# A change to a kernel

A Trainium2 kernel in raw Bass. Each change is traced through the code before it is run; then its result is given, and at the end why.

## The inputs

From the reference program:

~~~python
kernel_name = 'mk_rec_standalone_d1_rec_r8_ede5ce'
_drawn_inputs = setup_inputs
def setup_inputs(seed: int=0):
    np.random.seed(seed)
    _w = jnp.asarray
    def _rec_inputs():
        import jax
        import jax.numpy as jnp
        _rk = jax.random.key(seed)
        r_mask = jax.random.randint(jax.random.fold_in(_rk, 1), (512, 200), 0, 2, jnp.int32)
        return r_mask
    r_mask = _rec_inputs()
    def _L0_rec_setup():
        import jax, jax.numpy as jnp
        import numpy as np
        B, S, D = (512, 200, 64)
        POS_DIM = 2
        H1, H2 = (80, 40)
        NEG_INF = -1000000000.0
        key = jax.random.key(seed)
        ks = jax.random.split(key, 12)
        scale = lambda fan_in: 1.0 / np.sqrt(fan_in)
        return {'sequence_emb': jax.random.normal(ks[0], (B, S, D), dtype=jnp.float32), 'target_emb': jax.random.normal(ks[1], (B, D), dtype=jnp.float32), 'mask': jax.random.randint(ks[2], (B, S), 0, 2, dtype=jnp.int32), 'pos_emb': jax.random.normal(ks[3], (S, POS_DIM), dtype=jnp.float32) * 0.02, 'proj_w': jax.random.normal(ks[4], (D + POS_DIM, D), dtype=jnp.float32) * scale(D + POS_DIM), 'proj_b': jnp.zeros((D,), dtype=jnp.float32), 'w1': jax.random.normal(ks[5], (4 * D, H1), dtype=jnp.float32) * scale(4 * D), 'b1': jnp.zeros((H1,), dtype=jnp.float32), 'w2': jax.random.normal(ks[6], (H1, H2), dtype=jnp.float32) * scale(H1), 'b2': jnp.zeros((H2,), dtype=jnp.float32), 'w3': jax.random.normal(ks[7], (H2, 1), dtype=jnp.float32) * scale(H2), 'b3': jnp.zeros((1,), dtype=jnp.float32)}
    _L0_rec_all = _L0_rec_setup()
    _L0_rec_in = {k: v for k, v in _L0_rec_all.items() if k in ('sequence_emb', 'target_emb', 'pos_emb', 'proj_w', 'proj_b', 'w1', 'b1', 'w2', 'b2', 'w3', 'b3')}
    del _L0_rec_all
    return {'r_mask': r_mask, 'L0_rec_sequence_emb': _L0_rec_in['sequence_emb'], 'L0_rec_target_emb': _L0_rec_in['target_emb'], 'L0_rec_pos_emb': _L0_rec_in['pos_emb'], 'L0_rec_proj_w': _L0_rec_in['proj_w'], 'L0_rec_proj_b': _L0_rec_in['proj_b'], 'L0_rec_w1': _L0_rec_in['w1'], 'L0_rec_b1': _L0_rec_in['b1'], 'L0_rec_w2': _L0_rec_in['w2'], 'L0_rec_b2': _L0_rec_in['b2'], 'L0_rec_w3': _L0_rec_in['w3'], 'L0_rec_b3': _L0_rec_in['b3']}
def setup_inputs(seed=0):
    import zlib
    import numpy as np
    out = dict(_drawn_inputs(seed))
    spreads = {'L0_rec_proj_b': (0.0, 2.0), 'L0_rec_b1': (0.0, 2.0), 'L0_rec_b2': (0.0, 2.0)}
    factors = {'L0_rec_pos_emb': 64.0}
    for name, (base, spread) in spreads.items():
        noise = np.random.default_rng([zlib.crc32(name.encode()), seed]).standard_normal(out[name].shape)
        drawn = base * np.exp(spread * noise) if base else spread * noise
        out[name] = jnp.asarray(drawn.astype(out[name].dtype))
    for name, factor in factors.items():
        out[name] = (out[name] * factor).astype(out[name].dtype)
    return out
~~~

## The kernel

This version passes the check below. Lines that stand in the diff are not repeated here, as marked.

~~~python
import concourse.bass as bass
from concourse import mybir
from contextlib import ExitStack
def din_attention_program(nc, r_mask, seq, target, pos_emb, proj_w, proj_b, w1, b1, w2, b2, w3, b3, out):
    fp32 = mybir.dt.float32
    i32 = mybir.dt.int32
    ALU = mybir.AluOpType
    ACT = mybir.ActivationFunctionType
    AX = mybir.AxisListType
    B, S, D = seq.shape
    H1, H2 = w2.shape
    POS = pos_emb.shape[1]
    P = 128
    Q = B // P
    NP = S // 2
    NQ = S // 4
# ... lines 17 to 57 stand in the diff
            return ctx.enter_context(nc.psum_tensor(name, [P, n], fp32))
# ... lines 59 to 64 stand in the diff
        proj_t2 = sb("proj_t2", [D, 2, D])
        proj_p2 = sb("proj_p2", [POS, 2, D])
        proj_b2 = sb("proj_b2", [P, 1])
        w1_sb = sb("w1_sb", [P, 4, H1])
        w1a, w1b, w1c, w1d = (w1_sb[:, n, :] for n in range(4))
# ... lines 70 to 105 stand in the diff
        E = [sb(f"E{r}", [P, Q, BLK + 1]) for r in range(2)]
        mix = sb("mix", [P, Q, BLK, D + 1])
# ... lines 108 to 119 stand in the diff
        s_small = sem("first_biases_loaded")
        s_w2 = sem("w2_loaded")
        s_late = sem("w3_and_biases_loaded")
        s_mask = sem("mask_loaded")
        s_zero = sem("columns_cleared")
        s_set = sem("gpsimd_setup")
# ... lines 126 to 133 stand in the diff
        s_za = sem("targets_added_first_units")
        s_zb = sem("targets_added_last_units")
        s_ha = sem("hidden1_first_units_done")
        s_hb = sem("hidden1_last_units_done")
        s_l2 = sem("layer2_done")
        s_g = sem("hidden2_done")
        s_l3 = sem("layer3_done")
        s_rows = sem("rows_copied")
        s_st = sem("scores_transposed")
        s_fill = sem("scores_preset")
        s_soft = sem("softmax_step")
        s_exp = sem("exp_done")
        s_mix = sem("block_read")
        s_tree = sem("sum_step")
        s_sum = sem("block_summed")
# ... lines 149 to 185 stand in the diff
            sp.wait_ge(s_fin, 2)
            sp.dma_start(out_v, result[:, :, :]).then_inc(s_out, 16)
            sp.wait_ge(s_out, 16)
        @block.scalar
        def _(act):
# ... lines 191 to 250 stand in the diff
            pe.wait_ge(s_set, 2)
            for q in range(Q):
                last = nc.tensor.transpose(pA[0:D, q * P:(q + 1) * P], tgt_sb[:, q, :], ident[:, :])
            last.then_inc(s_pset, 1)
            pe.wait_ge(s_proj, 16 * N_PROJ)
# ... lines 256 to 393 stand in the diff
            steps = 1
            for c in range(NBLK):
# ... lines 396 to 401 stand in the diff
                    pool.wait_ge(s_sum, c)
                if c + 2 < NBLK:
                    nc.gpsimd.memset(masked[c % 2][:, :, 1:BLK + 1], NEG_INF).then_inc(s_fill, 1)
                nc.gpsimd.tensor_tensor(mix[:, :, 0:n, 0:D], seq_sb[c % RING][:, :, 0:n, :],
                                        e[:, :, 1:n + 1].unsqueeze(3).to_broadcast([P, Q, n, D]), ALU.mult)\
                  .then_inc(s_mix, 1)
                nc.gpsimd.tensor_copy(mix[:, :, 0:n, D], e[:, :, 1:n + 1]).then_inc(s_tree, 1)
                nc.gpsimd.tensor_tensor(acc[:, :, :], acc[:, :, :], e[:, :, 0:1].to_broadcast([P, Q, D + 1]), ALU.mult)\
                  .then_inc(s_tree, 1)
                steps += 2
                pool.wait_ge(s_mix, c + 1)
                while n > 1:
                    n //= 2
                    pool.wait_ge(s_tree, steps)
                    nc.gpsimd.tensor_tensor(mix[:, :, 0:n, :], mix[:, :, 0:n, :], mix[:, :, n:2 * n, :], ALU.add)\
                      .then_inc(s_tree, 1)
                    steps += 1
                pool.wait_ge(s_tree, steps)
                nc.gpsimd.tensor_tensor(acc[:, :, :], acc[:, :, :], mix[:, :, 0, :], ALU.add).then_inc(s_sum, 1)
# ... lines 421 to 444 stand in the diff
                half = slice(h * D, (h + 1) * D)
                nc.vector.tensor_tensor(wB[half, 0, h, :], w1_sb[half, 1, HALF:H1], w1_sb[half, 2, HALF:H1],
                                        ALU.subtract)
                nc.vector.tensor_copy(wB[half, 1, h, :], w1_sb[half, 3, HALF:H1])
# ... lines 449 to 491 stand in the diff
                    dve.wait_ge(s_mask, 16)
                nc.vector.copy_predicated(
                    masked[c % 2][:, :, 1:n + 1].rearrange("p q (j x) -> p q j x", j=NT),
                    mask_i[:, :, c * BLK:c * BLK + n].rearrange("p q (j x) -> p q j x", j=NT),
                    scores).then_inc(s_soft, 1)
                dve.wait_ge(s_soft, SOFT * c + 1)
                nc.vector.tensor_reduce(new_max, masked[c % 2][:, :, 0:n + 1], AX.X, ALU.max).then_inc(s_soft, 1)
                dve.wait_ge(s_soft, SOFT * c + 2)
                if c >= 2:
                    dve.wait_ge(s_exp, c - 1)
# ... lines 502 to 534 stand in the diff
            nc.vector.tensor_tensor(result[:, :, :], acc[:, :, 0:D], inv[:, :, :].to_broadcast([P, Q, D]), ALU.mult)\
              .then_inc(s_fin, 1)
_INS = ['r_mask', 'L0_rec_sequence_emb', 'L0_rec_target_emb', 'L0_rec_pos_emb', 'L0_rec_proj_w', 'L0_rec_proj_b',
        'L0_rec_w1', 'L0_rec_b1', 'L0_rec_w2', 'L0_rec_b2', 'L0_rec_w3', 'L0_rec_b3']
def kernel(**inputs):
    import numpy as _np
    import concourse.bacc as _bacc
    from concourse import mybir as _mybir
    from concourse.bass_utils import run_bass_kernel_spmd as _run
    nc = _bacc.Bacc("TRN2", target_bir_lowering=False, num_devices=1)
    arrays, args = {}, []
    for name in _INS:
        a = _np.ascontiguousarray(inputs[name])
        arrays[f"in_{name}"] = a
        args.append(nc.dram_tensor(f"in_{name}", a.shape, _mybir.dt.from_np(a.dtype), kind="ExternalInput").ap())
    b, _, d = inputs['L0_rec_sequence_emb'].shape
    out = nc.dram_tensor("out_dram", (b, d), _mybir.dt.float32, kind="ExternalOutput").ap()
    din_attention_program(nc, *args, out)
    r = _run(nc, [arrays], core_ids=[0])
    return r.results[0]["out_dram"]
~~~

## The check

Each version is built for the chip and then run in the instruction-level simulator with its race detector on. The run must end, and the outputs must be finite and agree with the reference within bounds. A version can fail by a data race, a semaphore race, a deadlock, NaN or inf, wrong values, a read of memory that it has not written, or a refusal by the build. The simulator fills memory that was never written with NaN and refuses most reads of bytes that still belong to an earlier tile.

## Change 1, to the kernel above

~~~diff
--- before.py
+++ after.py
@@ -17,41 +17,34 @@
     NGRP = S // 8
     BLK = 16
     NBLK = -(-S // BLK)
-    PPB = BLK // 2
     TILE = 32
     NT = P // TILE
-    PPT = PPB // NT
+    PPT = BLK // 2 // NT
+    SQ = B // TILE
     HALF = 64
     HB = H1 - HALF
     NEG_INF = -1000000000.0
     LOWEST = -3.0e38
-    NX, NZA, NZB, NG, RING = 8, 4, 2, 2, 4
-    FIRST = 4
-    L1_LAG, HID_LAG = 1, 1
-    L1B_LAG, ZB_LAG, HB_LAG, L2_LAG, G_LAG = 1, 2, 2, 2, 3
-    L3_LAG, ROWS_LAG, ST_LAG, SOFT_LAG, EXP_LAG = 3, 4, 4, 4, 4
-    END = NQ + 4
+    NX, NZA, NZB, NG, RING, SQRING = 8, 4, 2, 12, 2, 4
     def steps_of(c):
         return min(BLK, S - c * BLK)
     def pairs_of(c):
         return steps_of(c) // 2
     def last_pair(c):
         return (c * BLK + steps_of(c)) // 2 - 1
-    def group_ending(u):
-        return u // 2 if 0 <= u < NQ and u % 2 == 1 else None
     def block_of_last_group(g):
         c = g * 8 // BLK
         return c if 0 <= g < NGRP and 4 * g + 3 == last_pair(c) else None
-    def block_ending(u):
-        g = group_ending(u)
-        return None if g is None else block_of_last_group(g)
-    seq_v = seq.rearrange("(p q) s d -> p q s d", q=Q)
-    mask_v = r_mask.rearrange("(p q) s -> p q s", q=Q)
-    tgt_v = target.rearrange("(p q) d -> p q d", q=Q)
-    out_v = out.rearrange("(p q) d -> p q d", q=Q)
+    L2_LAG, L3_LAG, ST_LAG = 1, 2, 3
+    END = NGRP + ST_LAG
+    seq_v = seq.rearrange("(q p) s d -> p q s d", p=P)
+    seq_sq = seq.rearrange("(r k) (m i) (h d) -> i h r k m d", r=TILE, i=2, h=2)
+    mask_v = r_mask.rearrange("(q p) s -> p q s", p=P)
+    tgt_v = target.rearrange("(q p) d -> p q d", p=P)
+    out_v = out.rearrange("(q p) d -> p q d", p=P)
     ctx = ExitStack()
     with ctx:
-        ctx.enter_context(nc.allow_non_contiguous_dma(reason="a few small vectors and the transposed position table"))
+        ctx.enter_context(nc.allow_non_contiguous_dma(reason="squares of 32 features, small vectors, the position table"))
         def sb(name, shape, dt=fp32):
             return ctx.enter_context(nc.sbuf_tensor(name, shape, dt))
         def ps(name, n=512):
@@ -59,6 +52,7 @@
         def sem(name):
             return ctx.enter_context(nc.semaphore(name))
         seq_sb = [sb(f"seq_sb{r}", [P, Q, BLK, D]) for r in range(RING)]
+        squares = [sb(f"squares{r}", [P, SQ, 4, TILE]) for r in range(SQRING)]
         mask_i = sb("mask_i", [P, Q, S], i32)
         tgt_sb = sb("tgt_sb", [P, Q, D])
         pos_t = sb("pos_t", [POS, S])
@@ -70,36 +64,38 @@
         b1_a = sb("b1_a", [1, 2, HALF])
         b1_b = sb("b1_b", [1, 8, HB])
         w2_raw = sb("w2_raw", [H1, H2])
+        w2_two = sb("w2_two", [P, H2])
         b2_2 = sb("b2_2", [P, 1])
         w3_2 = sb("w3_2", [P, 1])
         b3_sb = sb("b3_sb", [P, 1])
         ident = sb("ident", [P, P])
         ones = sb("ones", [P, 1])
-        ones_row = sb("ones_row", [1, 512])
+        first_act = sb("first_act", [P, 1])
         w_seq = sb("w_seq", [P, H1])
         wB = sb("wB", [P, 3, 2, HB])
-        w_tgtA = sb("w_tgtA", [D, 2, HALF])
-        w_tgtB = sb("w_tgtB", [D, 8, HB])
+        w_tgt2 = sb("w_tgt2", [P, P])
         tgt_t = sb("tgt_t", [D, 512])
         T2 = sb("T2", [P, 512])
         P_t = sb("P_t", [D, S])
         P_pair = sb("P_pair", [P, NP])
         UA = sb("UA", [P, 512])
         UB = sb("UB", [P, 512])
+        b1_2 = sb("b1_2", [P, 2])
         VA = sb("VA", [P, S])
         VB = sb("VB", [P, NGRP])
         w2s = sb("w2s", [H1, 2, HALF])
-        w2AB = sb("w2AB", [P, 3, HALF])
-        w2A = w2AB[:, 0, :]
-        w2B = w2AB[:, 1:3, :].rearrange("k a m -> k (a m)")
+        w2A = sb("w2A", [P, HALF])
+        w2B = sb("w2B", [P, 2, HALF])
+        repeat = sb("repeat", [H1, 8, HB])
+        parity = sb("parity", [P, 2, 1])
         w3s = sb("w3s", [P, PPT, TILE])
         bias2 = sb("bias2", [P, 1])
         bias3 = sb("bias3", [P, 1])
-        X1 = [sb(f"X1_{r}", [P, 512]) for r in range(NX)]
+        X1 = [sb(f"X1_{r}", [P, 4, 512]) for r in range(NX // 4)]
         X2 = [sb(f"X2_{r}", [P, 512]) for r in range(NX)]
         HidA = [sb(f"HidA{r}", [P, 2, 512]) for r in range(NZA)]
         HidB = [sb(f"HidB{r}", [P, 512]) for r in range(NZB)]
-        G = [[sb(f"G{r}_{m}", [P, 512]) for m in range(PPB)] for r in range(NG)]
+        G = [sb(f"G{r}", [P, 512]) for r in range(NG)]
         rows = sb("rows", [P, 512])
         masked = [sb(f"masked{r}", [P, Q, BLK + 1]) for r in range(2)]
         shifted = [sb(f"shifted{r}", [P, Q, BLK + 1]) for r in range(2)]
@@ -108,12 +104,13 @@
         acc = sb("acc", [P, Q, D + 1])
         inv = sb("inv", [P, Q, 1])
         result = sb("result", [P, Q, D])
-        pTr = [ps(f"pTr{i}") for i in range(2)]
         pA = ps("pA", 1024)
+        pL3, pST = pA[:, 0:512], pA[:, 512:1024]
+        pB = ps("pB")
+        pT = ps("pT")
         pL2 = [ps(f"pL2{i}") for i in range(4)]
-        pB, pL3, pST = pL2[0], pL2[1], pL2[2]
         s_seq = [sem(f"seq_loaded{r}") for r in range(RING)]
-        s_seq0 = sem("first_steps_loaded")
+        s_sq = [sem(f"squares_loaded{r}") for r in range(SQRING)]
         s_tgt = sem("target_loaded")
         s_proj = sem("projection_loaded")
         s_w1 = sem("w1_loaded")
@@ -126,8 +123,7 @@
         s_pset = sem("tensor_setup")
         s_vset = sem("vector_setup")
         s_aset = sem("scalar_setup")
-        s_tr = sem("pair_transposed")
-        s_x1 = sem("pair_copied")
+        s_x1 = sem("quad_transposed")
         s_x2 = sem("products_written")
         s_l1a = sem("layer1_first_units_done")
         s_l1b = sem("layer1_last_units_done")
@@ -149,37 +145,46 @@
         s_fin = sem("final_step")
         s_out = sem("output_stored")
         SOFT = 4
-        TGT_T, P_SET, W_SET, V_SET, W2_SET, W3_SET, UA_SET, UB_SET, BIAS_SET = range(1, 10)
-        TGT_TR, P_MM, T_MM, V_MM, UA_MM, UB_MM, SUM2_MM, SUM3_MM = range(1, 9)
-        N_PROJ, N_W1, N_SMALL, N_LATE = 3, 2, 2, 15
+        TGT_T, P_SET, W_SET, B1_SET, V_SET, W2_SET, W3_SET, U_SET, BIAS_SET = range(1, 10)
+        TGT_TR, P_MM, T_MM, B1_MM, V_MM, U_MM, W2_MM, SUM_MM = range(1, 9)
+        N_PROJ, N_W1, N_SMALL, N_W2, N_LATE = 3, 2, 4, 3, 5
         block = ctx.enter_context(nc.Block())
+        def load_squares(queue, g, j):
+            i, h = divmod(j, 2)
+            queue.dma_start(squares[g % SQRING][j * TILE:(j + 1) * TILE, :, :, :],
+                            seq_sq[i, h, :, :, 4 * g:4 * g + 4, :]).then_inc(s_sq[g % SQRING], 16)
         @block.sync
         def _(sp):
             sp.dma_start(tgt_sb[:, :, :], tgt_v).then_inc(s_tgt, 16)
             sp.dma_start(proj_t2[:, :, :], proj_w[0:D, :].unsqueeze(1).to_broadcast([D, 2, D])).then_inc(s_proj, 16)
+            for j in range(2):
+                load_squares(sp, 0, j)
             sp.dma_start(w1_sb[0:D, :, :], w1.rearrange("(n d) h -> d n h", d=D)).then_inc(s_w1, 16)
             for h in range(2):
                 sp.dma_start(proj_b2[h * D:(h + 1) * D, :], proj_b.rearrange("(d a) -> d a", a=1))\
                   .then_inc(s_small, 16)
-            b1_row = b1.rearrange("(a h) -> a h", a=1)
-            sp.dma_start(b1_a[:, :, :], b1_row[:, 0:HALF].unsqueeze(1).to_broadcast([1, 2, HALF])).then_inc(s_w2, 16)
-            sp.dma_start(b1_b[:, :, :], b1_row[:, HALF:H1].unsqueeze(1).to_broadcast([1, 8, HB])).then_inc(s_w2, 16)
-            sp.dma_start(seq_sb[0][:, :, FIRST:BLK, :], seq_v[:, :, FIRST:BLK, :]).then_inc(s_seq[0], 16)
-            sp.dma_start(w2_raw[:, :], w2).then_inc(s_w2, 16)
+            for j in range(4):
+                load_squares(sp, 1, j)
             sp.wait_ge(s_zero, 1)
-            for h in range(2):
-                sp.dma_start(w2AB[h * HALF:(h + 1) * HALF, 0, 0:H2], w2[0:HALF, :]).then_inc(s_late, 16)
-                for j in range(4):
-                    at = 32 * j + HB * h
-                    sp.dma_start(w2AB[at:at + HB, 1 + h, 0:H2], w2[HALF:H1, :]).then_inc(s_late, 16)
             for h in range(2):
                 sp.dma_start(b2_2[h * HALF:h * HALF + H2, :], b2.rearrange("(h a) -> h a", a=1)).then_inc(s_late, 16)
                 sp.dma_start(w3_2[h * HALF:h * HALF + H2, :], w3).then_inc(s_late, 16)
             sp.dma_start(b3_sb[:, :], b3.rearrange("(a b) -> a b", a=1).to_broadcast([P, 1])).then_inc(s_late, 16)
-            sp.dma_start(mask_i[:, :, :], mask_v).then_inc(s_mask, 16)
-            for c in range(1, NBLK):
-                if c >= RING:
-                    sp.wait_ge(s_mix, c - RING + 1)
+            for g in range(2, NGRP):
+                if g >= SQRING:
+                    sp.wait_ge(s_x1, 2 * (g - SQRING) + 2)
+                for j in range(4):
+                    load_squares(sp, g, j)
+                if g == 2:
+                    sp.dma_start(mask_i[:, :, :], mask_v).then_inc(s_mask, 16)
+                if g % 2 == 1:
+                    c = (g - 3) // 2
+                    if c >= RING:
+                        sp.wait_ge(s_mix, c - RING + 1)
+                    sp.dma_start(seq_sb[c % RING][:, :, :, :], seq_v[:, :, c * BLK:(c + 1) * BLK, :])\
+                      .then_inc(s_seq[c % RING], 16)
+            for c in range((NGRP - 4) // 2 + 1, NBLK):
+                sp.wait_ge(s_mix, c - RING + 1)
                 n = steps_of(c)
                 sp.dma_start(seq_sb[c % RING][:, :, 0:n, :], seq_v[:, :, c * BLK:c * BLK + n, :])\
                   .then_inc(s_seq[c % RING], 16)
@@ -191,60 +196,59 @@
             act.dma_start(proj_p2[:, :, :], proj_w[D:D + POS, :].unsqueeze(1).to_broadcast([POS, 2, D]))\
                .then_inc(s_proj, 16)
             act.dma_start(pos_t[:, :], pos_emb.rearrange("s j -> j s")).then_inc(s_proj, 16)
+            for j in range(2, 4):
+                load_squares(act, 0, j)
             act.dma_start(w1_sb[D:2 * D, :, :], w1.rearrange("(n d) h -> d n h", d=D)).then_inc(s_w1, 16)
-            act.dma_start(seq_sb[0][:, :, 0:FIRST, :], seq_v[:, :, 0:FIRST, :]).then_inc(s_seq0, 16)
+            b1_row = b1.rearrange("(a h) -> a h", a=1)
+            act.dma_start(b1_a[:, :, :], b1_row[:, 0:HALF].unsqueeze(1).to_broadcast([1, 2, HALF])).then_inc(s_small, 16)
+            act.dma_start(b1_b[:, :, :], b1_row[:, HALF:H1].unsqueeze(1).to_broadcast([1, 8, HB])).then_inc(s_small, 16)
+            act.wait_ge(s_set, 1)
+            nc.scalar.activation(first_act[:, :], ones[:, :], ACT.Tanh)
             act.wait_ge(s_pset, T_MM)
-            act.wait_ge(s_small, 16 * N_SMALL)
-            nc.scalar.activation(T2[:, :], pA[:, 512:1024], ACT.Identity, bias=proj_b2[:, 0:1]).then_inc(s_aset, 1)
-            def copy_pair(p):
-                act.wait_ge(s_tr, p + 1)
-                if p >= NX:
-                    act.wait_ge(s_l1b, (p - NX) // 4 + 1)
-                nc.scalar.activation(X1[p % NX][:, :], pTr[p % 2][:, :], ACT.Copy).then_inc(s_x1, 1)
+            nc.scalar.activation(T2[:, :], pT[:, :], ACT.Copy).then_inc(s_aset, 1)
+            act.dma_start(w2_raw[:, :], w2).then_inc(s_w2, 16)
+            for h in range(2):
+                act.dma_start(w2_two[h * HALF:(h + 1) * HALF, :], w2[0:HALF, :]).then_inc(s_w2, 16)
+            def first_units(u):
+                act.wait_ge(s_za, u + 1)
+                for i in range(2):
+                    h = HidA[u % NZA][:, i, :]
+                    last = nc.scalar.activation(h, h, ACT.Tanh, scale=0.5, bias=VA[:, 4 * u + i:4 * u + i + 1])
+                last.then_inc(s_ha, 1)
             def second_layer(p):
-                c, m = divmod(p, PPB)
                 act.wait_ge(s_l2, p // 4 + 1)
-                if c >= NG and m == 0:
-                    act.wait_ge(s_l3, c - NG + 1)
+                if p >= NG:
+                    act.wait_ge(s_l3, (p - NG) * 2 // BLK + 1)
                 if p == 0:
                     act.wait_ge(s_vset, BIAS_SET)
-                nc.scalar.activation(G[c % NG][m][:, :], pL2[p % 4][:, :], ACT.Tanh, scale=0.5, bias=bias2[:, 0:1])\
+                nc.scalar.activation(G[p % NG][:, :], pL2[p % 4][:, :], ACT.Tanh, scale=0.5, bias=bias2[:, 0:1])\
                   .then_inc(s_g, 1)
-            for u in range(END):
-                c = block_ending(u - ROWS_LAG)
+            for n in range(END):
+                g = n - L2_LAG
+                if 0 <= g < NGRP:
+                    act.wait_ge(s_zb, g + 1)
+                    nc.scalar.activation(HidB[g % NZB][:, :], HidB[g % NZB][:, :], ACT.Tanh, scale=0.5,
+                                         bias=VB[:, g:g + 1]).then_inc(s_hb, 1)
+                if n < NGRP:
+                    first_units(2 * n)
+                if 0 <= g < NGRP:
+                    for j in range(4):
+                        second_layer(4 * g + j)
+                c = block_of_last_group(n - L3_LAG)
                 if c is not None:
                     act.wait_ge(s_l3, c + 1)
                     if c > 0:
                         act.wait_ge(s_st, c)
-                    nc.scalar.activation(rows[:, :], pL3[:, :], ACT.Identity, bias=bias3[:, 0:1]).then_inc(s_rows, 1)
-                g2 = group_ending(u - G_LAG)
-                if g2 is not None:
-                    second_layer(4 * g2)
-                if u < NQ:
-                    copy_pair(2 * u)
-                    copy_pair(2 * u + 1)
-                if g2 is not None:
-                    for j in range(1, 4):
-                        second_layer(4 * g2 + j)
-                g = group_ending(u - HB_LAG)
-                if g is not None:
-                    act.wait_ge(s_zb, g + 1)
-                    nc.scalar.activation(HidB[g % NZB][:, :], HidB[g % NZB][:, :], ACT.Tanh, scale=0.5,
-                                         bias=VB[:, g:g + 1]).then_inc(s_hb, 1)
-                v = u - HID_LAG
-                if 0 <= v < NQ:
-                    act.wait_ge(s_za, v + 1)
-                    for i in range(2):
-                        h = HidA[v % NZA][:, i, :]
-                        last = nc.scalar.activation(h, h, ACT.Tanh, scale=0.5, bias=VA[:, 4 * v + i:4 * v + i + 1])
-                    last.then_inc(s_ha, 1)
-                c = block_ending(u - EXP_LAG)
+                    nc.scalar.activation(rows[:, :].rearrange("p (r k) -> p r k", k=SQ), pL3.rearrange("p (k r) -> p r k", r=TILE), ACT.Identity, bias=bias3[:, 0:1]).then_inc(s_rows, 1)
+                if n < NGRP:
+                    first_units(2 * n + 1)
+                c = block_of_last_group(n - ST_LAG)
                 if c is not None:
                     act.wait_ge(s_soft, SOFT * c + 3)
                     if c >= 2:
                         act.wait_ge(s_sum, c - 1)
-                    n = steps_of(c) + 1
-                    nc.scalar.activation(E[c % 2][:, :, 0:n], shifted[c % 2][:, :, 0:n], ACT.Exp).then_inc(s_exp, 1)
+                    w = steps_of(c) + 1
+                    nc.scalar.activation(E[c % 2][:, :, 0:w], shifted[c % 2][:, :, 0:w], ACT.Exp).then_inc(s_exp, 1)
         @block.tensor
         def _(pe):
             pe.wait_ge(s_tgt, 16)
@@ -256,138 +260,137 @@
             nc.tensor.matmul(pL2[0][:, 0:S], proj_p2[:, :, :].rearrange("k a m -> k (a m)"), pos_t[:, :],
                              start=True, stop=True).then_inc(s_pset, 1)
             pe.wait_ge(s_vset, TGT_T)
-            nc.tensor.matmul(pA[:, 512:1024], proj_t2[:, :, :].rearrange("k a m -> k (a m)"), tgt_t[:, :],
+            nc.tensor.matmul(pT[:, :], proj_t2[:, :, :].rearrange("k a m -> k (a m)"), tgt_t[:, :],
                              start=True, stop=True).then_inc(s_pset, 1)
-            w_tgtA_2d = w_tgtA[:, :, :].rearrange("k a m -> k (a m)")
-            w_tgtB_2d = w_tgtB[:, :, :].rearrange("k a m -> k (a m)")
+            pe.wait_ge(s_small, 16 * N_SMALL)
+            nc.tensor.matmul(pL2[3][:, 0:1], b1_a[:, :, :].rearrange("k a m -> k (a m)"), ones[0:1, :],
+                             start=True, stop=True)
+            nc.tensor.matmul(pL2[3][:, 1:2], b1_b[:, :, :].rearrange("k a m -> k (a m)"), ones[0:1, :],
+                             start=True, stop=True).then_inc(s_pset, 1)
             def wB_2d(n):
                 return wB[:, n, :, :].rearrange("k a m -> k (a m)")
             def setup_biases():
                 pe.wait_ge(s_vset, W_SET)
-                nc.tensor.matmul(pL2[1][:, 0:S], w_tgtA_2d, P_t[:, :], start=True, stop=True)
+                nc.tensor.matmul(pL2[1][:, 0:S], w_tgt2[0:D, :], P_t[:, :], start=True, stop=True)
                 for j in range(4):
                     last = nc.tensor.matmul(pL2[2][32 * j:32 * j + 32, 0:NGRP], wB_2d(2), P_pair[:, j:NP:4],
                                             start=True, stop=True)
                 last.then_inc(s_pset, 1)
             def setup_targets():
                 pe.wait_ge(s_aset, 1)
+                nc.tensor.matmul(pL2[0][:, :], w_tgt2[0:D, :], T2[0:D, :], start=True, stop=True)
+                nc.tensor.matmul(pB[:, :], w_tgt2[D:2 * D, :], T2[D:2 * D, :], start=True, stop=True)\
+                  .then_inc(s_pset, 1)
+            def setup_layer2():
+                pe.wait_ge(s_vset, V_SET)
                 pe.wait_ge(s_set, 3)
-                pe.wait_ge(s_w2, 16 * 3)
-                nc.tensor.matmul(pL2[3][:, :], w_tgtA_2d, T2[0:D, :], start=True, stop=False)
-                nc.tensor.matmul(pL2[3][:, :], b1_a[:, :, :].rearrange("k a m -> k (a m)"), ones_row[:, :],
-                                 start=False, stop=True).then_inc(s_pset, 1)
-                nc.tensor.matmul(pL2[0][:, :], w_tgtB_2d, T2[0:D, :], start=True, stop=False)
-                nc.tensor.matmul(pL2[0][:, :], b1_b[:, :, :].rearrange("k a m -> k (a m)"), ones_row[:, :],
-                                 start=False, stop=True).then_inc(s_pset, 1)
-            def setup_sums():
+                pe.wait_ge(s_w2, 16 * N_W2)
+                nc.tensor.matmul(pL2[2][:, 0:H2], repeat[HALF:H1, :, :].rearrange("k a m -> k (a m)"),
+                                 w2_raw[HALF:H1, :], start=True, stop=True).then_inc(s_pset, 1)
                 pe.wait_ge(s_vset, W3_SET)
                 nc.tensor.matmul(pL2[1][:, 0:1], w2s[:, :, :].rearrange("k a m -> k (a m)"), ones[0:H1, :],
-                                 start=True, stop=True).then_inc(s_pset, 1)
+                                 start=True, stop=True)
                 nc.tensor.matmul(pL2[1][:, 8:9], w3s[0:H2, 0, 0:1].to_broadcast([H2, P]), ones[0:H2, :],
                                  start=True, stop=True).then_inc(s_pset, 1)
-            def transpose_pair(p):
-                c, s = divmod(2 * p, BLK)
-                if p == 0:
-                    pe.wait_ge(s_seq0, 16)
-                elif s == (FIRST if c == 0 else 0):
-                    pe.wait_ge(s_seq[c % RING], 16 * (c // RING + 1))
-                if p >= 2:
-                    pe.wait_ge(s_x2, p - 1)
-                for q in range(Q):
-                    last = nc.tensor.transpose(
-                        pTr[p % 2][:, q * P:(q + 1) * P],
-                        seq_sb[c % RING][:, q, s:s + 2, :].rearrange("p s d -> p (s d)"), ident[:, :])
-                last.then_inc(s_tr, 1)
+            def x1(p):
+                return X1[p // 4 % 2][:, p % 4, :]
+            def x2(p):
+                return X2[p % NX][:, :]
             def layer1_first(u):
                 pe.wait_ge(s_x2, 2 * u + 2)
                 if u >= 1:
                     pe.wait_ge(s_za, u)
-                for w, x in ((w_seq[:, 0:HALF], X1), (w1_sb[:, 3, 0:HALF], X2)):
+                for w, x in ((w_seq[:, 0:HALF], x1), (w1_sb[:, 3, 0:HALF], x2)):
                     for k in range(2):
                         for i in range(2):
                             half = slice(i * D, (i + 1) * D)
                             last = nc.tensor.matmul(pA[k * HALF:(k + 1) * HALF, i * 512:(i + 1) * 512], w[half, :],
-                                                    x[(2 * u + k) % NX][half, :], start=(x is X1), stop=(x is X2))
+                                                    x(2 * u + k)[half, :], start=(x is x1), stop=(x is x2))
                 last.then_inc(s_l1a, 1)
             def layer1_last(g):
                 if g >= 1:
-                    pe.wait_ge(s_g, 4 * (g - 1) + 1)
-                for n, x in ((0, X1), (1, X2)):
+                    pe.wait_ge(s_zb, g)
+                for n, x in ((0, x1), (1, x2)):
                     for j in range(4):
-                        last = nc.tensor.matmul(pB[32 * j:32 * j + 32, :], wB_2d(n), x[(4 * g + j) % NX][:, :],
+                        last = nc.tensor.matmul(pB[32 * j:32 * j + 32, :], wB_2d(n), x(4 * g + j),
                                                 start=(n == 0), stop=(n == 1))
                 last.then_inc(s_l1b, 1)
-            def layer2(g):
-                c = block_of_last_group(g - 1) if g >= 1 else None
+            def layer2_first(g):
+                if g >= 1:
+                    pe.wait_ge(s_g, 4 * g)
+                else:
+                    pe.wait_ge(s_vset, BIAS_SET)
                 for k in range(2):
                     u = 2 * g + k
                     pe.wait_ge(s_ha, u + 1)
-                    if k == 0:
-                        pe.wait_ge(s_zb, g + 1)
-                        if g >= 1:
-                            pe.wait_ge(s_g, 4 * g)
-                        if c is not None:
-                            pe.wait_ge(s_rows, c + 1)
-                    elif c is not None:
-                        pe.wait_ge(s_soft, SOFT * (c + 1))
                     for i in range(2):
                         for r in range(2):
                             half = slice(r * HALF, (r + 1) * HALF)
                             nc.tensor.matmul(pL2[2 * k + r][i * HALF:(i + 1) * HALF, :], w2A[half, :],
                                              HidA[u % NZA][half, i, :], start=True, stop=False)
+            def layer2_last(g):
                 pe.wait_ge(s_hb, g + 1)
                 for j in range(4):
                     quarter = slice(32 * j, 32 * j + 32)
-                    last = nc.tensor.matmul(pL2[j][:, :], w2B[quarter, :], HidB[g % NZB][quarter, :],
-                                            start=False, stop=True)
+                    last = nc.tensor.matmul(pL2[j][:, :], w2B[quarter, :, :].rearrange("k a m -> k (a m)"),
+                                            HidB[g % NZB][quarter, :], start=False, stop=True)
                 last.then_inc(s_l2, 1)
-            def layer3(c):
+            def layer3(c, quads):
+                pe.wait_ge(s_za, quads)
                 pe.wait_ge(s_g, last_pair(c) + 1)
                 per = pairs_of(c) // NT
                 for k in range(per):
                     for j in range(NT):
-                        last = nc.tensor.matmul(pL3[j * TILE:(j + 1) * TILE, :], w3s[:, k, :],
-                                                G[c % NG][j * per + k][:, :], start=(k == 0), stop=(k == per - 1))
+                        p = c * BLK // 2 + j * per + k
+                        last = nc.tensor.matmul(pL3[j * TILE:(j + 1) * TILE, :], w3s[:, k, :], G[p % NG][:, :],
+                                                start=(k == 0), stop=(k == per - 1))
                 last.then_inc(s_l3, 1)
-            def transpose_scores(c):
+            def transpose_scores(c, quads):
+                pe.wait_ge(s_za, quads)
                 pe.wait_ge(s_rows, c + 1)
                 for q in range(Q):
                     last = nc.tensor.transpose(pST[:, q * P:(q + 1) * P], rows[:, q * P:(q + 1) * P], ident[:, :])
                 last.then_inc(s_st, 1)
-            for u in range(END):
-                if u < NQ:
-                    transpose_pair(2 * u)
-                    transpose_pair(2 * u + 1)
-                if u == 0:
-                    setup_biases()
-                    setup_targets()
-                if u == 1:
-                    setup_sums()
-                c = block_ending(u - ST_LAG)
+            setup_biases()
+            setup_targets()
+            pe.wait_ge(s_vset, U_SET)
+            for n in range(END):
+                if n < NGRP:
+                    c = block_of_last_group(n - 1 - L3_LAG)
+                    if c is not None:
+                        pe.wait_ge(s_rows, c + 1)
+                    c = block_of_last_group(n - 1 - ST_LAG)
+                    if c is not None:
+                        pe.wait_ge(s_soft, SOFT * (c + 1))
+                    layer1_first(2 * n)
+                g = n - L2_LAG
+                if 0 <= g < NGRP:
+                    layer2_first(g)
+                if n < NGRP:
+                    layer1_first(2 * n + 1)
+                if n == 0:
+                    setup_layer2()
+                if 0 <= g < NGRP:
+                    layer2_last(g)
+                c = block_of_last_group(n - ST_LAG)
                 if c is not None:
-                    transpose_scores(c)
-                v = u - L1_LAG
-                if 0 <= v < NQ:
-                    layer1_first(v)
-                g = group_ending(u - L1B_LAG)
-                if g is not None:
-                    layer1_last(g)
-                g = group_ending(u - L2_LAG)
-                if g is not None:
-                    if g == 0:
-                        pe.wait_ge(s_vset, BIAS_SET)
-                    layer2(g)
-                c = block_ending(u - L3_LAG)
+                    transpose_scores(c, min(2 * n + 2, NQ))
+                c = block_of_last_group(n - L3_LAG)
                 if c is not None:
-                    layer3(c)
+                    layer3(c, min(2 * n + 2, NQ))
+                if n < NGRP:
+                    layer1_last(n)
         @block.gpsimd
         def _(pool):
+            nc.gpsimd.memset(ones[:, :], 1.0)
             nc.gpsimd.memset(ident[:, :], 0.0).then_inc(s_set, 1)
-            nc.gpsimd.memset(ones[:, :], 1.0)
             pool.wait_ge(s_set, 1)
             nc.gpsimd.affine_select(out=ident[:, :], in_=ident[:, :], compare_op=ALU.not_equal, fill=1.0, base=0,
                                     pattern=[[-1, P]], channel_multiplier=1).then_inc(s_set, 1)
-            nc.gpsimd.memset(ones_row[:, :], 1.0).then_inc(s_set, 1)
+            pool.wait_ge(s_set, 2)
+            nc.gpsimd.tensor_copy(repeat[HALF:H1, :, :], ident[HALF:H1, HALF:H1].unsqueeze(1).to_broadcast([HB, 8, HB]))\
+              .then_inc(s_set, 1)
+            pool.wait_ge(s_set, 3)
             for r in range(2):
                 nc.gpsimd.memset(masked[r][:, :, 1:BLK + 1], NEG_INF).then_inc(s_fill, 1)
             nc.gpsimd.memset(acc[:, :, :], 0.0).then_inc(s_tree, 1)
@@ -396,6 +399,7 @@
                 n = steps_of(c)
                 e = E[c % 2]
                 pool.wait_ge(s_exp, c + 1)
+                pool.wait_ge(s_seq[c % RING], 16 * (c // RING + 1))
                 if c == 0:
                     pool.wait_ge(s_tree, steps)
                 else:
@@ -421,24 +425,45 @@
         @block.vector
         def _(dve):
             nc.vector.memset(b2_2[:, :], 0.0)
-            nc.vector.memset(w2AB[:, :, :], 0.0)
             nc.vector.memset(w3_2[:, :], 0.0).then_inc(s_zero, 1)
             nc.vector.memset(wB[:, :, :, :], 0.0).then_inc(s_zero, 1)
             nc.vector.memset(w2s[:, :, :], 0.0)
+            nc.vector.memset(w2A[:, :], 0.0)
+            nc.vector.memset(w2B[:, :, :], 0.0)
             nc.vector.memset(w3s[:, :, :], 0.0)
             nc.vector.memset(masked[0][:, :, 0:1], LOWEST)
+            def transpose_quad(u):
+                g, k = divmod(u, 2)
+                dve.wait_ge(s_sq[g % SQRING], 64 * (g // SQRING + 1))
+                if g >= 2:
+                    dve.wait_ge(s_l1b, g - 1)
+                nc.vector.transpose(X1[g % 2][:, 2 * k:2 * k + 2, :],
+                                    squares[g % SQRING][:, :, 2 * k:2 * k + 2, :].rearrange("p k m d -> p m k d"))\
+                  .then_inc(s_x1, 1)
+            def products(u):
+                dve.wait_ge(s_x1, u + 1)
+                for p in (2 * u, 2 * u + 1):
+                    if p >= NX:
+                        dve.wait_ge(s_l1b, (p - NX) // 4 + 1)
+                    nc.vector.scalar_tensor_tensor(out=X2[p % NX][:, :], in0=pT[:, :], scalar=P_pair[:, p:p + 1],
+                                                   in1=X1[p // 4 % 2][:, p % 4, :], op0=ALU.add, op1=ALU.mult)\
+                      .then_inc(s_x2, 1)
             dve.wait_ge(s_pset, TGT_TR)
-            nc.vector.tensor_copy(tgt_t[:, :], pA[0:D, 0:512]).then_inc(s_vset, 1)
+            nc.vector.tensor_copy(tgt_t[:, :].rearrange("d (k r) -> d k r", r=TILE),
+                                  pA[0:D, 0:512].rearrange("d (r k) -> d k r", k=SQ)).then_inc(s_vset, 1)
             dve.wait_ge(s_pset, P_MM)
-            nc.vector.tensor_copy(P_t[:, :], pL2[0][0:D, 0:S])
+            dve.wait_ge(s_small, 16 * N_SMALL)
+            nc.vector.tensor_scalar(P_t[:, :], pL2[0][0:D, 0:S], proj_b2[0:D, 0:1], None, ALU.add)
             for h in range(2):
                 half = slice(h * D, (h + 1) * D)
-                last = nc.vector.tensor_copy(P_pair[half, :], pL2[0][half, h:S:2])
+                last = nc.vector.tensor_scalar(P_pair[half, :], pL2[0][half, h:S:2], proj_b2[half, 0:1], None, ALU.add)
             last.then_inc(s_vset, 1)
             dve.wait_ge(s_w1, 16 * N_W1)
-            for w, n, h0, h1 in ((w_tgtA, 2, 0, HALF), (w_tgtB, 8, HALF, H1)):
-                nc.vector.tensor_tensor(w[:, :, :], w1_sb[0:D, 0, h0:h1].unsqueeze(1).to_broadcast([D, n, h1 - h0]),
-                                        w1_sb[0:D, 2, h0:h1].unsqueeze(1).to_broadcast([D, n, h1 - h0]), ALU.add)
+            for h, n, h0, h1 in ((0, 2, 0, HALF), (1, 8, HALF, H1)):
+                half = slice(h * D, (h + 1) * D)
+                nc.vector.tensor_tensor(w_tgt2[half, :].rearrange("p (n h) -> p n h", n=n),
+                                        w1_sb[half, 0, h0:h1].unsqueeze(1).to_broadcast([D, n, h1 - h0]),
+                                        w1_sb[half, 2, h0:h1].unsqueeze(1).to_broadcast([D, n, h1 - h0]), ALU.add)
             nc.vector.tensor_tensor(w_seq[:, :], w1b, w1c, ALU.subtract)
             dve.wait_ge(s_zero, 2)
             for h in range(2):
@@ -449,43 +474,52 @@
                 last = nc.vector.tensor_tensor(wB[half, 2, h, :], w1_sb[half, 0, HALF:H1], w1_sb[half, 2, HALF:H1],
                                                ALU.add)
             last.then_inc(s_vset, 1)
-            def targets_and_biases():
-                dve.wait_ge(s_pset, V_MM)
-                for h in range(2):
-                    half = slice(h * HALF, (h + 1) * HALF)
-                    nc.vector.tensor_scalar(VA[half, 0:S - 2 * h], pL2[1][half, 2 * h:S], 0.5, None, ALU.mult)
-                nc.vector.tensor_scalar(VB[:, :], pL2[2][:, 0:NGRP], 0.5, None, ALU.mult).then_inc(s_vset, 1)
-                dve.wait_ge(s_w2, 16 * 3)
-                dve.wait_ge(s_late, 16 * N_LATE)
-                nc.vector.tensor_scalar(w2AB[:, :, :], w2AB[:, :, :], 0.5, None, ALU.mult)
+            transpose_quad(0)
+            dve.wait_ge(s_vset, W_SET)
+            dve.wait_ge(s_aset, 1)
+            products(0)
+            dve.wait_ge(s_pset, B1_MM)
+            nc.vector.tensor_copy(b1_2[:, :], pL2[3][:, 0:2]).then_inc(s_vset, 1)
+            dve.wait_ge(s_vset, B1_SET)
+            dve.wait_ge(s_pset, V_MM)
+            for h in range(2):
+                half = slice(h * HALF, (h + 1) * HALF)
+                nc.vector.tensor_scalar(VA[half, 0:S - 2 * h], pL2[1][half, 2 * h:S], b1_2[half, 0:1], 0.5,
+                                        ALU.add, ALU.mult)
+            nc.vector.tensor_scalar(VB[:, :], pL2[2][:, 0:NGRP], b1_2[:, 1:2], 0.5, ALU.add, ALU.mult).then_inc(s_vset, 1)
+            dve.wait_ge(s_w2, 16 * N_W2)
+            nc.vector.tensor_scalar(w2A[:, 0:H2], w2_two[:, :], 0.5, None, ALU.mult)
+            for i in range(2):
+                last = nc.vector.tensor_scalar(w2s[:, i, 0:H2], w2_raw[:, :], 0.5, None, ALU.mult)
+            last.then_inc(s_vset, 1)
+            dve.wait_ge(s_late, 16 * N_LATE)
+            flat = w3s[:, :, :].rearrange("p k c -> p (k c)")
+            for i in range(2):
+                half = slice(i * HALF, i * HALF + H2)
+                last = nc.vector.tensor_scalar(flat[half, i::TILE + 2],
+                                               w3_2[half, :].to_broadcast([H2, PPT]), 0.5, None, ALU.mult)
+            last.then_inc(s_vset, 1)
+            dve.wait_ge(s_pset, U_MM)
+            nc.vector.tensor_copy(UA[:, :], pL2[0][:, :])
+            nc.vector.tensor_copy(UB[:, :], pB[:, :]).then_inc(s_vset, 1)
+            transpose_quad(1)
+            products(1)
+            def layer2_weights():
+                dve.wait_ge(s_set, 2)
+                nc.vector.tensor_reduce(parity[:, :, :], ident[:, :].rearrange("p (j i h) -> p i j h", j=4, i=2), AX.XY,
+                                        ALU.add).then_inc(s_zero, 1)
+                dve.wait_ge(s_zero, 3)
+                dve.wait_ge(s_pset, W2_MM)
                 for i in range(2):
-                    last = nc.vector.tensor_scalar(w2s[:, i, 0:H2], w2_raw[:, :], 0.5, None, ALU.mult)
-                last.then_inc(s_vset, 1)
-                flat = w3s[:, :, :].rearrange("p k c -> p (k c)")
-                for i in range(2):
-                    half = slice(i * HALF, i * HALF + H2)
-                    last = nc.vector.tensor_scalar(flat[half, i::TILE + 2],
-                                                   w3_2[half, :].to_broadcast([H2, PPT]), 0.5, None, ALU.mult)
-                last.then_inc(s_vset, 1)
-                dve.wait_ge(s_pset, UA_MM)
-                nc.vector.tensor_copy(UA[:, :], pL2[3][:, :]).then_inc(s_vset, 1)
-                dve.wait_ge(s_pset, UB_MM)
-                nc.vector.tensor_copy(UB[:, :], pL2[0][:, :]).then_inc(s_vset, 1)
-            def later_biases():
-                dve.wait_ge(s_pset, SUM3_MM)
+                    nc.vector.tensor_scalar(w2B[:, i, 0:H2], pL2[2][:, 0:H2], parity[:, i, :], 0.5, ALU.mult, ALU.mult)
+                dve.wait_ge(s_pset, SUM_MM)
                 nc.vector.tensor_scalar(bias2[:, :], pL2[1][:, 0:1], b2_2[:, 0:1], 0.5, ALU.add, ALU.mult)
                 nc.vector.tensor_tensor(bias3[:, :], pL2[1][:, 8:9], b3_sb[:, :], ALU.add).then_inc(s_vset, 1)
-            def products(p):
-                dve.wait_ge(s_x1, p + 1)
-                if p >= NX:
-                    dve.wait_ge(s_l1b, (p - NX) // 4 + 1)
-                nc.vector.scalar_tensor_tensor(out=X2[p % NX][:, :], in0=T2[:, :], scalar=P_pair[:, p:p + 1],
-                                               in1=pTr[p % 2][:, :], op0=ALU.add, op1=ALU.mult).then_inc(s_x2, 1)
-            new_max = pST[:, :].rearrange("p (q x) -> p q x", q=Q)[:, :, TILE - 1:TILE]
+            new_max = pST.rearrange("p (q x) -> p q x", q=Q)[:, :, TILE - 1:TILE]
             def softmax_step(c):
                 n = steps_of(c)
                 x = n // NT
-                scores = pST[:, :].rearrange("p (q j x) -> p q j x", q=Q, j=NT)[:, :, :, 0:x]
+                scores = pST.rearrange("p (q j x) -> p q j x", q=Q, j=NT)[:, :, :, 0:x]
                 dve.wait_ge(s_st, c + 1)
                 dve.wait_ge(s_fill, c + 1)
                 if c == 0:
@@ -502,33 +536,37 @@
                 nc.vector.tensor_tensor(shifted[c % 2][:, :, 0:n + 1], masked[c % 2][:, :, 0:n + 1],
                                         new_max.to_broadcast([P, Q, n + 1]), ALU.subtract).then_inc(s_soft, 1)
                 nc.vector.tensor_copy(masked[(c + 1) % 2][:, :, 0:1], new_max).then_inc(s_soft, 1)
-            for u in range(END):
-                g = group_ending(u - ZB_LAG)
-                if g is not None:
-                    dve.wait_ge(s_l1b, g + 1)
-                    if g >= NZB:
-                        dve.wait_ge(s_l2, g - NZB + 1)
-                    nc.vector.tensor_tensor(HidB[g % NZB][:, :], pB[:, :], UB[:, :], ALU.add).then_inc(s_zb, 1)
-                if u == 0:
-                    dve.wait_ge(s_vset, P_SET)
-                    dve.wait_ge(s_aset, 1)
-                if u < NQ:
-                    products(2 * u)
-                    products(2 * u + 1)
-                if u == 0:
-                    targets_and_biases()
-                    later_biases()
-                    dve.wait_ge(s_vset, UB_SET)
-                c = block_ending(u - SOFT_LAG)
+            def targets_first(u):
+                dve.wait_ge(s_l1a, u + 1)
+                if u >= NZA:
+                    dve.wait_ge(s_l2, (u - NZA) // 2 + 1)
+                nc.vector.tensor_tensor(HidA[u % NZA][:, :, :], pA[:, :].rearrange("p (i b) -> p i b", i=2),
+                                        UA[:, :].unsqueeze(1).to_broadcast([P, 2, 512]), ALU.add).then_inc(s_za, 1)
+            def targets_last(g):
+                dve.wait_ge(s_l1b, g + 1)
+                if g >= NZB:
+                    dve.wait_ge(s_l2, g - NZB + 1)
+                nc.vector.tensor_tensor(HidB[g % NZB][:, :], pB[:, :], UB[:, :], ALU.add).then_inc(s_zb, 1)
+            dve.wait_ge(s_vset, U_SET)
+            for n in range(END):
+                if 0 <= n - 1 < NGRP:
+                    targets_last(n - 1)
+                if n + 1 < NGRP:
+                    transpose_quad(2 * n + 2)
+                if n < NGRP:
+                    targets_first(2 * n)
+                if n + 1 < NGRP:
+                    products(2 * n + 2)
+                    transpose_quad(2 * n + 3)
+                if n < NGRP:
+                    targets_first(2 * n + 1)
+                if n == 0:
+                    layer2_weights()
+                c = block_of_last_group(n - ST_LAG)
                 if c is not None:
                     softmax_step(c)
-                v = u - L1_LAG
-                if 0 <= v < NQ:
-                    dve.wait_ge(s_l1a, v + 1)
-                    if v >= NZA:
-                        dve.wait_ge(s_l2, (v - NZA) // 2 + 1)
-                    nc.vector.tensor_tensor(HidA[v % NZA][:, :, :], pA[:, :].rearrange("p (i b) -> p i b", i=2),
-                                            UA[:, :].unsqueeze(1).to_broadcast([P, 2, 512]), ALU.add).then_inc(s_za, 1)
+                if n + 1 < NGRP:
+                    products(2 * n + 3)
             dve.wait_ge(s_sum, NBLK)
             nc.vector.reciprocal(inv[:, :, :], acc[:, :, D:D + 1]).then_inc(s_fin, 1)
             dve.wait_ge(s_fin, 1)
~~~

### Trace

1. Hunks in order.
- Constants: PPB and the old lags go. NG=12 single G tiles, RING=2, SQRING=4, L2/L3/ST lags 1/2/3, END=NGRP+3=28. Batch layout becomes (q p), with a `seq_sq` view.
- Buffers: `squares`, `w2_two`, `w_tgt2`, `b1_2`, `repeat`, `parity`, `first_act` are new; X1 becomes two [P,4,512] tiles.
- PSUM: pTr goes. pA has two banks, with pL3 and pST now aliasing them; pB and pT take one each, pL2 four.
- Semaphores: `s_sq` is new; `s_seq0` and `s_tr` go.
- Sync: square loads, later seq_sb loads.
- ScalarE: no pair copies; new order of tanh, rows, exp.
- TensorE: no pair transposes; b1 and w2 go through matmuls; layer3 and transpose_scores share pA.
- GpSimd: `repeat`, and a wait on s_seq.
- VectorE: 32×32 transposes, new setup, new loop.

2. Space. PSUM: 2+1+1+4 = 8 banks, exactly full. SBUF: RING falling from 4 to 2 frees 32 KiB, squares take 4×8 KiB, X1 stays at 16 KiB, and G falls from 32 to 24 KiB. There is no growth.

3. Column order. Does X1's column match the target's? `squares` partition is 32j+r, with j=2i+h and batch b=16r+k. A blockwise transpose puts feature 64i+32h+d on partitions and column 32k+r on the free axis. `tgt_t` is written as (k r) from pA's (r k), whose column is b under (q p). They match. `rows` is written back as (r k) from pL3's (k r), which restores b, and the four score transposes give p within q, the layout of mask_v. The Trainium skill gives VectorE the 32×32 blocks, SBUF to SBUF; it does not say whether a [P,2,16,32] input with a [P,2,512] output is accepted. Element counts are equal.

4. Setup. P_pair and P_t now carry proj_b while T2 does not, so `pT + P_pair` is the old sum. U uses T2 without bias and V uses P_t with bias: the total is unchanged. b1 enters through `b1_2` in VA and VB, both halved. In pL2[2], VB is read before V_SET, and `setup_layer2` waits for V_SET before overwriting. In pL2[1], VA is read before the same mark and the sums follow W3_SET. pL2[0] and pB are read before U_SET, for which PE waits. `parity` sums ident over j and h, giving 1 for the partitions of parity i; `s_zero` 3 guards its read. Layer 2 starts after BIAS_SET. This closes.

5. Square loads. Group g adds 64 to its slot; `transpose_quad` waits for `64 * (g // SQRING + 1)`. For g=4 the loader waits for s_x1 ≥ 2, both quads of group 0. For g=24 it waits for 42, the quads of group 20. X1 slot g%2 is rewritten after s_l1b ≥ g-1, which is layer1_last(g-2), following both layer1_first calls on PE. Ordered.

6. Could seq_sb loads block squares? Block c is loaded at g=2c+3 after s_mix ≥ c-1, so block c-2 must be softmaxed, at n=2c. That pass transposes group 2c+1 at most, and squares through 2c+3 are already issued. No cycle.

7. G ring. `second_layer(p)` with p=12 waits for s_l3 ≥ 1, and p=20 for 2. Pair 12 belongs to group 3, run at n=4; layer3(0) is issued at n=3. For p=99 the wait is (87*2)//16+1 = 11, layer3(10), issued at n=23. Closed.

8. Loop order among PE, VectorE and ScalarE. At pass n PE needs s_x2 ≥ 4n+2, produced by products(2n) at VectorE pass n-1. targets_first(2n) needs s_l2 ≥ n-1, from PE pass n-1. products(2n+2) needs s_l1b ≥ n, issued at the end of PE pass n-1. No deadlock.

9. pA sharing, middle trip. layer3(0) at n=3 waits for s_za ≥ 8, so both pA reads of that pass are over. At n=4, `pe.wait_ge(s_rows, 1)` precedes layer1_first(8). transpose_scores(0) comes at n=4 after s_za ≥ 10; at n=5, `s_soft ≥ 4` precedes layer1_first(10). The next pST writer, transpose_scores(1) at n=6, is behind that. Ordered.

10. pA sharing, last trips. Both protective waits sit under `if n < NGRP`, so none is issued for n ≥ 25. Which softmax steps lose theirs? The wait for s_soft of block c falls at n=2c+5: block 9 at n=23, block 10 at n=25 (skipped), block 11 at n=27 (skipped).
- Block 10: transpose_scores(11) is at n=26. Before it, layer2_last(24) at n=25 waits for s_hb ≥ 25, hence s_zb ≥ 25, hence targets_last(24), which follows softmax_step(10) on VectorE's FIFO. Ordered through that chain.
- Block 11: softmax_step(11) runs at VectorE n=26 and reads pST through `scores` and `new_max` until its fourth step. transpose_scores(12) runs at PE n=27, because block 12 ends at group 24.

11. What does transpose_scores(12) wait for? `s_za ≥ 50`: done by targets_first(49) at n=24. `s_rows ≥ 13`: rows(12), whose waits are `s_l3 ≥ 13` and `s_st ≥ 12`. layer3(12) waits for s_g ≥ 100, s_za ≥ 50 and, through the preceding transpose_scores(11), s_rows ≥ 12. None of these comes after softmax_step(11). ScalarE would pick up s_soft ≥ 47 in exp(11), but at n=26 the rows activation is written before exp(11), so s_rows 13 does not carry it. No zb, za or x2 increment follows softmax_step(11).

12. Timing. transpose_scores(11) raises s_st to 12, which releases softmax_step(11). PE goes straight on to four layer3(12) matmuls, ScalarE copies 512 columns, and PE then writes pST. Meanwhile VectorE is in a chain of four dependent operations on the same bank, two of which also use pST for new_max storage. An overlap is possible, and TensorE write against VectorE access in one bank and quadrant is the collision that the Trainium skill's PSUM page describes.

13. Does pL3 suffer likewise? layer3(12) at n=26 comes after s_rows ≥ 12, so rows(11) has been read. Closed.

14. Ranking. The setup and the steady state hold as printed; the shape of the transpose operands is the only doubt at build. The unordered pair on pST at blocks 11 and 12 exists on every schedule, because no wait joins them. The forecast is a data race in the tail, which might otherwise corrupt the last scores.

Verdict before the run: it fails with a data race (chance of passing: 7 in 100).

### Result

The version failed with a data race.

~~~text
PsumBankConflict: PSUM bank conflict (core 0): PE WRITE(pA) and the earlier DVE READ(pA) both use PSUM bank 1, partitions 0-31, and nothing orders them: the earlier instruction is DVE instruction #310 and engine PE is only synchronized with DVE instructions through #306.
Prior Instruction I-3184 : DVE TensorCopy out=[dt.float32@masked0_set:[[68, 128], [17, 4]]] in=[dt.float32@pA_set+543:[[1024, 128], [128, 4]]]  update:S[softmax_step]++1
Current Instruction I-2166 :  PE Matmult wait:S[rows_copied]>=13 out=[dt.float32@pA_set+512:[[1024, 128], [1, 128]]] in=[dt.float32@ident_set:[[128, 128], [1, 128]], dt.float32@rows_set:[[512, 128], [1, 128]]] start_tensor_calc=True stop_tensor_calc=True is_transpose=True tile_size=(128, 128) tile_position=(0, 0) 
~~~

## Trying a fix

Steps 10 to 12 found this fault. The PE transpose waiting for `rows_copied` at 13 is `transpose_scores(12)`; DVE #310, the `masked0` copy from `pA` column 543, is the fourth instruction of `softmax_step(11)`. PE knows DVE only through #306 and needs `s_soft` at 48.

~~~diff
--- before.py
+++ after.py
@@ -347,4 +347,6 @@
                 last.then_inc(s_l3, 1)
             def transpose_scores(c, quads):
+                if c > 0:
+                    pe.wait_ge(s_soft, SOFT * c)
                 pe.wait_ge(s_za, quads)
                 pe.wait_ge(s_rows, c + 1)
~~~

For block 12 the wait asks for 48, the count after the copy in `softmax_step(11)`, so every `pST` access precedes the new write. Blocks 10 and 11 gain the same direct order. No cycle appears: `softmax_step(11)` needs `s_st` at 12, already raised at pass 26, and `s_exp` at 10, not `exp(11)`. Remaining risk is a second fault in the last output or a numerical mismatch that the conflict hid. Chance of passing: 88 in 100.

The patched version passed the check.

The run confirms that the wait closes the reported pair in the simulator; the patched version was not run on a chip. It is a real cure that keeps the shared bank, and makes PE wait until `softmax_step(11)` ends. "Blocks 10 and 11 gain the same direct order" is false for 10: `transpose_scores(10)` already follows the loop's wait for `s_soft` 40 at n=23, while `transpose_scores(11)` does gain a direct wait.

## Why change 1 failed

The deciding rule is that two engines may not touch one PSUM bank and quadrant with nothing ordering them. The Trainium skill's PSUM page calls a TensorE write and a VectorE read there at the same time a hardware collision, one that raises an error and mostly gives the reader wrong data. Before the change, `layer2(24)` waited for `s_soft` 48, and PE issued it ahead of the next scores.

The trace in hindsight. The trace's forecast was right, and steps 10 and 11 decided it.

One detail in step 12 is false: "two of which also use pST for new_max storage". Three do: the reduce writes `new_max`, and the subtract and the copy read it; the predicated copy reads `scores` in the same bank.

Step 10's indirect chain for block 10 recounts correctly. Step 3's doubt about the transpose operand shapes is settled for build and simulator, since the patched version, which adds only waits, passes.

To carry over. When a change aliases a PSUM bank and hangs its release wait on a pipeline stage that stops early, recount the drain iterations and check that each later writer of the bank is still ordered after the other engines' last reads and writes there.
